# A change to a kernel

A Trainium2 kernel in raw Bass. Each change is traced through the code before it is run; then its result is given, and at the end why.

## The inputs

From the reference program:

~~~python
kernel_name = 'mk_xattn_ffn_d2_seqx_r4_b0ce83'
~~~

The reference program's inputs, by name, type and shape:

~~~text
x: float32 [16, 128, 256]
ctx_768: float32 [16, 128, 192]
L0_xattn_ln1_g: float32 [256]
L0_xattn_ln1_b: float32 [256]
L0_xattn_ln2_g: float32 [192]
L0_xattn_ln2_b: float32 [192]
L0_xattn_Wq: float32 [256, 256]
L0_xattn_bq: float32 [256]
L0_xattn_Wk: float32 [192, 256]
L0_xattn_bk: float32 [256]
L0_xattn_Wv: float32 [192, 256]
L0_xattn_bv: float32 [256]
L0_xattn_Wo: float32 [256, 256]
L0_xattn_bo: float32 [256]
L0_ffn_slot_init: float32 [64, 256]
L0_ffn_slot_scale: float32 [64, 1]
L0_ffn_w1: float32 [128, 512]
L0_ffn_b1: float32 [128]
L0_ffn_w2: float32 [64, 128]
L0_ffn_b2: float32 [64]
L0_ffn_gru_wih: float32 [768, 256]
L0_ffn_gru_whh: float32 [768, 256]
L0_ffn_gru_bih: float32 [768]
L0_ffn_gru_bhh: float32 [768]
L0_ffn_wv: float32 [256, 256]
L0_ffn_bv: float32 [256]
L0_ffn_wo: float32 [256, 256]
L0_ffn_bo: float32 [256]
L0_ffn_tau: float32 [1]
L1_xattn_Wq: float32 [256, 256]
L1_xattn_bq: float32 [256]
L1_xattn_Wk: float32 [192, 256]
L1_xattn_bk: float32 [256]
L1_xattn_Wv: float32 [192, 256]
L1_xattn_bv: float32 [256]
L1_xattn_W1: float32 [256, 512]
L1_xattn_b1: float32 [512]
L1_xattn_W2: float32 [512, 256]
L1_xattn_b2: float32 [256]
L1_ffn_gate_w: float32 [8, 256]
L1_ffn_w13_weight: float32 [8, 1024, 256]
L1_ffn_w2_weight: float32 [8, 256, 512]
~~~

## The kernel

This version passes the check below. Parts that the changes do not touch are left out, as marked.

~~~python
from contextlib import ExitStack
import numpy as np
import concourse.bass as bass
from concourse import mybir
F32 = mybir.dt.float32
ALU = mybir.AluOpType
ACT = mybir.ActivationFunctionType
AXX = mybir.AxisListType.X
P = 128
B, S, D = 16, 128, 256
DC = 192
KD = D // P
GB = 4
GT = GB * S
NG = B // GB
# ... lines 16 to 31 left out
KEEP, KEEP_N = columns([
    ("ident", P), ("ones", P), ("ones_half", 2 * 32), ("head_mask", HT8), ("half_mask", 2),
    ("ln1_g", KD), ("ln1_b", KD), ("ln2_g", KD), ("ln2_b", KD), ("bq", KD), ("bv", KD),
    ("b1", 1), ("bih", 6), ("bhh", 6), ("fbv", KD), ("abq", KD), ("abk", KD), ("ab1", H1 // P), ("row_next", 1), ("hole_row", 1),
# ... lines 36 to 40 left out
FOLD, FOLD_N = columns([
    ("WqT", KD * D), ("WkT", KD * D), ("Wq", KD * D), ("Wo", KD * D), ("WvT", KD * D), ("Wv", KD * D),
    ("whh", KD * 3 * D), ("fwv", KD * D), ("fwoT", KD * D), ("slots", KD * NSLOT),
])
ROWS, ROWS_N = columns([
    ("bo", D), ("slot_scale", NSLOT), ("b2", NSLOT), ("tau", 1), ("fbo", D), ("abv", D), ("ab2", D),
])
def build(nc, x_d, ctx_d, ctxT_d, keep_d, fold_d, rows_d, experts_d, xh_d, out_d):
    with ExitStack() as stack:
# ... lines 50 to 53 left out
        ps = stack.enter_context(nc.psum_tensor("ps", [P, 8, 512], F32))
# ... lines 55 to 65 left out
        def kept(name, t=1):
            at, n = KEEP[name]
            v = keep[:, at:at + n]
            return v.rearrange("p (t n) -> p t n", t=t) if t > 1 else v
        def fold(name, t=KD):
            at, n = FOLD[name]
            return ring[:, at:at + n].rearrange("p (t n) -> p t n", t=t)
        def row(name):
            at, n = ROWS[name]
            return rows[:, at:at + n]
        assert FOLD_N <= 6 * 1024
        ident, ones = kept("ident"), kept("ones")
        qk = sb("qk", [P, KD, D])
        vo = sb("vo", [P, KD, D])
        vo_row = sb("vo_row", [P, D])
        q_col = sb("q_col", [P, KD])
        u_col = sb("u_col", [P, KD])
        w_col = sb("w_col", [P, KD])
        spread = sb("spread", [P, 2 * KD, P])
# ... lines 85 to 91 left out
        fvo_row = sb("fvo_row", [P, D])
        a, b, c, d, e, f, XT0, X0, XH0 = (carve(1024) for _ in range(9))
        KT, Q1, YT = (carve(1024).rearrange("p (t n) -> p t n", t=KD) for _ in range(3))
        X0, XH0 = (v.rearrange("p (t n) -> p t n", t=GB) for v in (X0, XH0))
# ... lines 96 to 103 left out
        C = split(a[:, 0:GB * DC], GB)
# ... lines 105 to 117 left out
        norms = ("xh", "ch", "xh2", "xh3", "xh4")
# ... lines 119 to 122 left out
        mark = sb("mark", [P, 1])
# ... lines 124 to 135 left out
        prob, masked, first, second, picked, sums, sums2, total, place, work = (v.rearrange("p (b e) -> p b e", b=B) for v in spare[:10])
# ... lines 137 to 154 left out
        assert KEEP["aW2"][0] + KEEP["aW2"][1] - at >= 2 * (ROW + D + 2 * INTER)
        XI = [keep[:, at + ROW * n:at + ROW * (n + 1)] for n in range(2)]
        at += 2 * ROW
        XIT = [keep[:, at + D * n:at + D * n + D].rearrange("p (k n) -> p k n", k=KD) for n in range(2)]
        at += 2 * D
        HA = [keep[:, at + INTER * n:at + INTER * n + INTER] for n in range(2)]
        HAT = [keep[:, at + INTER * n:at + INTER * n + INTER].rearrange("p (k n) -> p k n", k=INTER // P) for n in range(2, 4)]
        YO = [spare_ot[:, D * n:D * n + D] for n in range(2)]
        keep_in, fold_in, rows_in = sem("keep_in"), sem("fold_in"), sem("rows_in")
        keep_in2 = sem("keep_in2")
        x_in, c_in, y_in, stored = (sem(t) for t in ("x_in", "c_in", "y_in", "stored"))
        names = ("xh ch ch_pad xT_ps xT cT_ps cT q_ps q v_ps v s_ps nm p pT_ps pT o_ps "
                 "xh2 xT2_ps xT2 h_ps h lg_ps top ex al aT_ps aT si_ps gi gx_ps rz rz_act n_pre n_act sn sv_ps sv fo_ps x2 "
                 "xh3 xb xT3_ps xT3 k_ps k v1_ps v1 q1_ps q1 f_ps f y_ps xh4 xT4_ps xT4 gl_ps gl "
                 "kb sc_ps sub exp pt_ps pt ot_ps ot")
        names += "".join(f" var_{m} rs_{m}" for m in norms)
        s = {n: sem("s_" + n) for n in names.split()}
        fold_ps, fold_ok = sem("fold_ps"), sem("fold_ok")
        v1_zero, half_set = sem("v1_zero"), sem("half_set")
        blank_set, hot_ok, placed = sem("blank_set"), sem("hot_ok"), sem("placed")
        early_in, late_in = ([sem(f"expert_in{n}") for n in range(h * NE // 2, (h + 1) * NE // 2)] for h in range(2))
        weights_ok, weights_in, asked = sem("weights_ok"), sem("weights_in"), sem("asked")
        g_diff, g_exp, picks, counted, routed = (sem(t) for t in ("g_diff", "g_exp", "picks", "counted", "routed"))
        xi_in = [sem(f"xi_in{u}") for u in range(2)]
        xt_ps, xt, gu_ps, silu, act_ok, ha_ps, ha, y_ps, y_ok, picked_ok, no_ok, turns, added = (
            sem("e_" + t) for t in ("xt_ps", "xt", "gu_ps", "silu", "act_ok", "ha_ps", "ha", "y_ps", "y_ok", "picked_ok", "no_ok", "turns", "added"))
        x_g = x_d.rearrange("(g b) p d -> g p b d", b=GB)
        c_g = ctx_d.rearrange("(g b) p d -> g p b d", b=GB)
        x3_g, xh_g = (t.rearrange("(g b) p d -> g p b d", b=GB)
                       for t in (v[0:B * S, 0:D].rearrange("(b p) d -> b p d", b=B) for v in (out_d, xh_d)))
        LAST, UNITS = NG - 1, 2 * GB
        AHEAD = 4
        XT_PS, Y_PS = ps[:, 4, 0:D], [ps[:, 5 + u, 0:D] for u in range(2)]
        def tiles_of(eng, step):
            with eng.Fori(0, (NT - 3) // 2) as m:
                step(2 * m + 1, 1, m)
                step(2 * m + 2, 0, m + 1)
        def bank(k):
            return ps[:, k, :]
        def attend_bank(u):
            return 7 if u < UNITS - 1 else 0
        def halves(k):
            return ps[:, k:k + 2, :].rearrange("p t (h n) -> p (t h) n", h=2)
        block = stack.enter_context(nc.Block())
        @block.sync
# ... lines 200 to 208 stand in the diff
                sp.dma_start(YT, ctxT_d[m]).then_inc(y_in, 16)
            def store(n):
                sp.wait_ge(s["xh4"], n + 1)
                sp.dma_start(x3_g[n], X4[:, :, :]).then_inc(stored, 16)
                sp.dma_start(xh_g[n], XH4[:, :, :]).then_inc(stored, 16)
            rows_of(0, first=True)
            sp.dma_start(keep[:, 0:KEEP_A], keep_d[:, 0:KEEP_A]).then_inc(keep_in, 16)
            sp.dma_start(ring[:, 0:FOLD_N], fold_d).then_inc(fold_in, 16)
            sp.dma_start(rows[:, :], rows_d.partition_broadcast(P)).then_inc(rows_in, 16)
            sp.dma_start(keep[:, KEEP_A:KEEP_N], keep_d[:, KEEP_A:KEEP_N]).then_inc(keep_in2, 16)
            context_of(0, first=True)
            for n in range(NE // 2):
                sp.dma_start(experts[:, n * EXP_N:(n + 1) * EXP_N], experts_d[n]).then_inc(early_in[n], 16)
            with sp.Fori(0, LAST) as n:
                rows_of(n + 1)
                context_of(n + 1)
                store(n)
            sp.wait_ge(s["x2"], NG)
            for n in range(NE // 2):
                if n == NE // 2 - 2:
                    sp.wait_ge(s["q1_ps"], NG)
                if n == NE // 2 - 1:
                    sp.wait_ge(s["sc_ps"], UNITS * NG)
                sp.dma_start(experts[:, (NE // 2 + n) * EXP_N:(NE // 2 + n + 1) * EXP_N], experts_d[NE // 2 + n]).then_inc(late_in[n], 16)
            store(LAST)
            sp.wait_ge(weights_ok, 1)
            sp.dma_start(xh_d[0:B * S, D:ROW].rearrange("(b p) e -> p b e", b=B), prob).then_inc(weights_in, 16)
            sp.wait_ge(added, 16 * NT)
        @block.gpsimd
        def _(pool):
            def root(n, name):
                pool.wait_ge(s["var_" + name], n + 1)
                pool.tensor_tensor(var[name][:, :], var[name][:, :], minus_half[:, :], ALU.pow).then_inc(s["rs_" + name], 1)
            def roots_in(m):
                root(m, "xh")
                pool.memset(CH[:, :, DC:D], 0.0).then_inc(s["ch_pad"], 1)
                root(m, "ch")
            def spread_keys(n, u):
                bb, t = u // 2, u % 2
                if u == 0:
                    pool.wait_ge(s["k"], n + 1)
                if u >= 2:
                    pool.wait_ge(s["sc_ps"], UNITS * n + u - 1)
                pool.tensor_tensor(KB[u % 2], KT[:, t, bb * S:(bb + 1) * S].unsqueeze(1).broadcast_to([P, HT8, S]),
                                   kept("head_mask").unsqueeze(2).broadcast_to([P, HT8, S]), ALU.mult).then_inc(s["kb"], 1)
            def add_bias(n):
                pool.wait_ge(s["xh3"], n + 1)
                pool.tensor_tensor(X1[:, :, :], X1[:, :, :],
                                   row("ab2").unsqueeze(1).broadcast_to([P, GB, D]), ALU.add).then_inc(s["xb"], 1)
            pool.memset(minus_half[:, :], -0.5).then_inc(half_set, 1)
            pool.wait_ge(half_set, 1)
            pool.memset(blank[:, :], 0.0).then_inc(blank_set, 1)
            roots_in(0)
            pool.memset(V1[:, :, :, :], 0.0).then_inc(v1_zero, 1)
            pool.wait_ge(rows_in, 16)
            root(0, "xh2")
            root(0, "xh3")
            with pool.Fori(0, LAST) as n:
                spread_keys(n, 0)
# ... lines 268 to 276 stand in the diff
                root(n + 1, "xh3")
            for u in range(UNITS):
                spread_keys(LAST, u)
            add_bias(LAST)
            root(LAST, "xh4")
            def fetch(t, u):
                if not isinstance(t, int) or t >= 2:
                    pool.wait_ge(picked_ok, t - 1)
                    pool.wait_ge(xt_ps, t - 1)
                    pool.sem_inc(asked, 1)
                pool.indirect_dma_start(out=XI[u], out_offset=None, in_=xh_d,
                                        in_offset=bass.IndirectOffsetOnAxis(ap=row_in[u][:, 0:1], axis=0)).then_inc(xi_in[u], 16)
            def add(t, u):
                pool.wait_ge(y_ok, t + 3)
                if not isinstance(t, int) or t:
                    pool.wait_ge(added, 16 * t)
                pool.wait_ge(no_ok, t + 1)
                pool.sem_inc(turns, 1)
                pool.indirect_dma_start(out=out_d, out_offset=bass.IndirectOffsetOnAxis(ap=row_out[u][:, 0:1], axis=0),
                                        in_=YO[u], in_offset=None, compute_op=ALU.add).then_inc(added, 16)
            pool.wait_ge(stored, 32 * (NG + 1))
            pool.wait_ge(weights_in, 16)
            pool.wait_ge(routed, 1)
            for t in range(AHEAD + 1):
                fetch(t, t % 2)
            add(0, 0)
            with pool.Fori(0, (NT - 1 - AHEAD) // 2) as m:
                for t, u in ((2 * m + AHEAD + 1, 1), (2 * m + AHEAD + 2, 0)):
                    fetch(t, u)
                    add(t - AHEAD, u)
            for t in range(NT - AHEAD, NT):
                add(t, t % 2)
        @block.scalar
        def _(act):
            def rows_turned(m):
                act.wait_ge(s["xT_ps"], m + 1)
                act.copy(xT0, ps[:, 0:2, :]).then_inc(s["xT"], 1)
            def context_turned(m):
                act.wait_ge(s["cT_ps"], m + 1)
                act.copy(CT[:, 0, :], bank(2))
                act.copy(CT[:, 1, :], bank(7)).then_inc(s["cT"], 1)
            def query(m):
                act.wait_ge(s["q_ps"], m + 1)
                for t in range(KD):
                    ins = act.activation(Q[:, t, :], bank(1 + t), ACT.Identity, bias=q_col[:, t:t + 1], scale=kept("ln2_g")[:, t:t + 1])
                ins.then_inc(s["q"], 1)
# ... lines 323 to 392 left out
            act.wait_ge(fold_ok, 2)
# ... lines 394 to 405 left out
            with act.Fori(0, LAST) as n:
# ... lines 407 to 435 left out
            query1(LAST)
            for u in range(UNITS):
                exp1(LAST, u)
                probs1_turned(LAST, u)
            hidden1(LAST)
            rows4_turned(LAST)
# ... lines 442 to 469 left out
        def _(pe):
            def mm(out, pairs):
                for k, (w, m) in enumerate(pairs):
                    ins = pe.matmul(out, w, m, start=(k == 0), stop=(k == len(pairs) - 1))
                return ins
# ... lines 475 to 481 left out
            def turn_x(m):
                pe.wait_ge(s["xh"], m + 1)
                turn_rows(XH0, (0, 1)).then_inc(s["xT_ps"], 1)
# ... lines 485 to 488 left out
            def query(m):
                pe.wait_ge(s["xT"], m + 1)
                pe.wait_ge(s["cT"], m + 1)
                for h in range(KD):
                    ins = mm(bank(1 + h), [(qk[:, k, h * P:(h + 1) * P], xT0[:, k, :]) for k in range(KD)])
                ins.then_inc(s["q_ps"], 1)
            def value(m):
                pe.wait_ge(s["q"], m + 1)
                for t in range(GB):
                    ins = mm(halves(0)[:, t, :], [(CT[:, k, t * S:(t + 1) * S], vo[:, k, :]) for k in range(KD)])
                ins.then_inc(s["v_ps"], 1)
            def score(m):
                pe.wait_ge(s["q"], m + 1)
                for t in range(GB):
                    tok = slice(t * S, (t + 1) * S)
                    ins = mm(bank(2)[:, tok], [(Q[:, k, tok], CT[:, k, tok]) for k in range(KD)])
# ... lines 505 to 510 left out
            def attend(m):
                pe.wait_ge(s["pT"], m + 1)
                pe.wait_ge(s["v"], m + 1)
                for t in range(GB):
                    ins = mm(halves(0)[:, t, :], [(PT[:, t, :], V[:, t, :])])
                ins.then_inc(s["o_ps"], 1)
            def turn_x2(m):
                pe.wait_ge(s["xh2"], m + 1)
                turn_rows(XH0, (2, 0)).then_inc(s["xT2_ps"], 1)
            def hidden(m):
                pe.wait_ge(s["xT2"], m + 1)
                mm(bank(1), [(w1[:, k, :], xT0[:, k, :]) for k in range(KD)]).then_inc(s["h_ps"], 1)
            def logits(m):
                pe.wait_ge(s["h"], m + 1)
                for t in range(GB):
                    ins = mm(bank(2)[:, t * NSLOT:(t + 1) * NSLOT], [(HT[:, t * S:(t + 1) * S], kept("w2"))])
                ins.then_inc(s["lg_ps"], 1)
            def slot_inputs(m):
                pe.wait_ge(s["al"], m + 1)
# ... lines 530 to 532 left out
                for k in range(KD):
                    for t in range(GB):
                        at = (k * GB + t) * NSLOT
                        mm(bank(1)[:, at:at + NSLOT], [(XH0[:, t, k * P:(k + 1) * P], AL[:, t, :])])
                mm(bank(2)[:, 0:GB * NSLOT], [(ones, AL.rearrange("p t n -> p (t n)"))]).then_inc(s["si_ps"], 1)
            def gates(m):
                pe.wait_ge(s["aT"], m + 1)
                pe.wait_ge(s["gi"], m + 1)
                for g, o in enumerate((0, 2, 1)):
                    for h in range(KD):
                        at = (g * KD + h) * P
                        ins = mm(bank(o)[:, h * 256:(h + 1) * 256], [(kept("wih", KD)[:, k, at:at + P], GI[:, k, :]) for k in range(KD)])
                ins.then_inc(s["gx_ps"], 1)
            def slot_values(m):
                pe.wait_ge(s["sn"], m + 1)
                for h in range(2):
                    ins = mm(bank(0)[:, h * D:(h + 1) * D], [(SN[:, k, h * P:(h + 1) * P], fvo[:, k, :]) for k in range(KD)])
                ins.then_inc(s["sv_ps"], 1)
            def slot_outputs(m):
                pe.wait_ge(s["sv"], m + 1)
                for t in range(GB):
                    ins = mm(halves(1)[:, t, :], [(AT[:, t // 2, t % 2, :], SV[:, t // 2, :])])
                ins.then_inc(s["fo_ps"], 1)
            def key(n):
                pe.wait_ge(y_in, 16 * (n + 1))
                for h in range(KD):
                    ins = mm(bank(5 + h), [(kept("aWk", KD)[:, k, h * P:(h + 1) * P], YT[:, k, :]) for k in range(KD)])
# ... lines 560 to 563 left out
            def value1(n):
                pe.wait_ge(s["k"], n + 1)
                for t in range(GB):
                    ins = mm(halves(5)[:, t, :], [(YT[:, k, t * S:(t + 1) * S], kept("aWv", KD)[:, k, :]) for k in range(KD)])
                ins.then_inc(s["v1_ps"], 1)
            def query1(n):
                pe.wait_ge(s["xT3"], n + 1)
                for h in range(KD):
                    ins = mm(bank(3 + h), [(kept("aWq", KD)[:, k, h * P:(h + 1) * P], xT0[:, k, :]) for k in range(KD)])
                ins.then_inc(s["q1_ps"], 1)
            def score1(n, u, at=3, ahead=1):
                bb, t = u // 2, u % 2
                pe.wait_ge(s["kb"], UNITS * n + u + 1)
                if u >= ahead:
                    pe.wait_ge(s["sub"], UNITS * n + u + 1 - ahead)
                elif not u:
                    pe.wait_ge(s["q1"], n + 1)
                for h in range(2):
                    ins = mm(bank(at + h), [(Q1[:, t, bb * S:(bb + 1) * S], KB[u % 2][:, 4 * h:4 * h + 4, :].rearrange("p h n -> p (h n)"))])
                ins.then_inc(s["sc_ps"], 1)
# ... lines 584 to 592 left out
            def attend1(n, u):
                bb, t = u // 2, u % 2
                pe.wait_ge(s["pt"], UNITS * n + u + 1)
                if 0 < u < UNITS - 1:
                    pe.wait_ge(s["ot"], UNITS * n + u)
                for st in range(4):
                    out = ps[32 * st:32 * st + 32, attend_bank(u), :]
                    mm(out[:, 0:S], [(V1[:, bb, o, 32 * (4 * t + st):32 * (4 * t + st) + 32], PQ[u % 2][:, 2 * st + o, :]) for o in range(2)])
                    ins = mm(out[:, S:2 * S], [(kept("ones_half", 2)[:, o, :], PQ[u % 2][:, 2 * st + o, :]) for o in range(2)])
                ins.then_inc(s["ot_ps"], 1)
            def hidden1(n):
                for own in (slice(0, GT - S), slice(GT - S, GT)):
                    pe.wait_ge(s["ot"], UNITS * (n + 1) - (0 if own.stop == GT else 2))
                    for m in range(H1 // P):
                        ins = mm(bank(3 + m)[:, own], [(kept("aW1", KD)[:, k, m * P:(m + 1) * P], OT[:, k, own]) for k in range(KD)])
                        if own.stop == GT:
                            ins.then_inc(s["f_ps"], 1)
            def outputs1(n, half):
                if not half:
                    pe.wait_ge(s["f"], n + 1)
                for t in (2 * half, 2 * half + 1):
                    ins = mm(halves(3)[:, t, :], [(HF[:, k, t * S:(t + 1) * S], kept("aW2", H1 // P)[:, k, :]) for k in range(H1 // P)])
                if half:
                    ins.then_inc(s["y_ps"], 1)
            def turn_x4(n):
                pe.wait_ge(s["xh4"], n + 1)
                turn_rows(XH4, (3, 4)).then_inc(s["xT4_ps"], 1)
            def gate_logits(n):
                pe.wait_ge(s["xT4"], n + 1)
                for t in range(GB):
                    ins = mm(bank(7)[:, t * NE:(t + 1) * NE], [(xT1[:, k, t * S:(t + 1) * S], kept("gate", KD)[:, k, :]) for k in range(KD)])
                ins.then_inc(s["gl_ps"], 1)
            w1 = kept("w1", 4)
            pe.wait_ge(keep_in, 16)
            turn_x(0)
            turn_context(0)
            pe.wait_ge(fold_in, 16)
            WqT, WkT, Wq, Wo, WvT, Wv = (fold(t) for t in ("WqT", "WkT", "Wq", "Wo", "WvT", "Wv"))
            for m in range(KD):
                mm(ps[:, 3, m * D:(m + 1) * D], [(WqT[:, k, m * P:(m + 1) * P], WkT[:, k, :]) for k in range(KD)])
                mm(ps[:, 4, m * D:(m + 1) * D], [(WvT[:, k, m * P:(m + 1) * P], Wo[:, k, :]) for k in range(KD)])
                mm(ps[:, 5, m:m + 1], [(Wq[:, k, m * P:(m + 1) * P], kept("ln1_b")[:, k:k + 1]) for k in range(KD)])
                mm(ps[:, 5, 2 + m:3 + m], [(Wv[:, k, m * P:(m + 1) * P], kept("ln2_b")[:, k:k + 1]) for k in range(KD)])
                ins = mm(ps[:, 6, m * D:(m + 1) * D], [(fold("fwv")[:, k, m * P:(m + 1) * P], fold("fwoT")[:, k, :]) for k in range(KD)])
            ins.then_inc(fold_ps, 1)
            pe.wait_ge(fold_ok, 1)
# ... lines 639 to 649 stand in the diff
                ins = mm(ps[:, 4, m * NSLOT:(m + 1) * NSLOT], [(fold("whh")[:, k, m * P:(m + 1) * P], slots[:, k, :]) for k in range(KD)])
            ins.then_inc(fold_ps, 1)
            turn_probs(0)
            attend(0)
            pe.wait_ge(fold_ok, 3)
            key(0)
            turn_x2(0)
            hidden(0)
            logits(0)
            value1(0)
            slot_inputs(0)
            gates(0)
            slot_values(0)
            slot_outputs(0)
            turn_x3(0)
# ... lines 665 to 672 stand in the diff
                value(n + 1)
                turn_probs1(n, 0)
                score1(n, 2)
                turn_probs1(n, 1)
                attend1(n, 0)
                turn_probs(n + 1)
                score1(n, 3)
                attend(n + 1)
                turn_probs1(n, 2)
                attend1(n, 1)
                score1(n, 4)
                turn_probs1(n, 3)
                attend1(n, 2)
                score1(n, 5)
                turn_probs1(n, 4)
                turn_x2(n + 1)
                attend1(n, 3)
                score1(n, 6)
                turn_probs1(n, 5)
                attend1(n, 4)
                hidden(n + 1)
                score1(n, 7)
                logits(n + 1)
                turn_probs1(n, 6)
                attend1(n, 5)
                turn_probs1(n, 7)
                attend1(n, 6)
                attend1(n, 7)
                hidden1(n)
                slot_inputs(n + 1)
                outputs1(n, 0)
                gates(n + 1)
                outputs1(n, 1)
                key(n + 1)
                slot_values(n + 1)
                slot_outputs(n + 1)
                value1(n + 1)
                turn_x4(n)
                turn_x3(n + 1)
                gate_logits(n)
            query1(LAST)
            score1(LAST, 0, 3, 2)
            for u in range(UNITS):
                if u + 1 < UNITS:
                    score1(LAST, u + 1, 0 if u % 2 == 0 else 3, 2)
                turn_probs1(LAST, u)
                if u:
                    attend1(LAST, u - 1)
            attend1(LAST, UNITS - 1)
            hidden1(LAST)
            outputs1(LAST, 0)
            outputs1(LAST, 1)
            turn_x4(LAST)
            gate_logits(LAST)
            pe.wait_ge(picks, 1)
            flat = picked.rearrange("p b e -> p (b e)")
            mm(ps[:, 0, 0:B * NE], [(kept("upper"), flat)])
            mm(ps[:, 1, 0:B * NE], [(ones, flat)]).then_inc(counted, 1)
# ... lines 731 to 753 left out
                ins.then_inc(gu_ps, 1)
            def turn_act(t, u):
                pe.wait_ge(act_ok, t + 1)
                for k in range(INTER // P):
                    ins = turn(ps[:, 7, k * P:(k + 1) * P], HA[u][:, k * P:(k + 1) * P])
                ins.then_inc(ha_ps, 1)
            def down(t, u):
                at = pe.value_load(e_id[0:1, bass.ds(t, 1)], min_val=0, max_val=NE - 1) * EXP_N
                pe.wait_ge(y_ok, t + 1)
                pe.wait_ge(ha, t + 1)
                for k in range(INTER // P):
                    ins = pe.matmul(Y_PS[u], HAT[u][:, k, :], experts[:, bass.ds(at + 2 * KD * INTER + k * D, D)],
                                    start=(k == 0), stop=(k == INTER // P - 1))
                ins.then_inc(y_ps, 1)
            def step(t, u, half):
                turn_in(t + 2, u, half + 1)
                gate_up(t + 1, 1 - u)
                down(t - 1, 1 - u)
                turn_act(t, u)
            turn_in(0, 0, 0)
            turn_in(1, 1, 0)
            gate_up(0, 0)
            turn_in(2, 0, 1)
            gate_up(1, 1)
            turn_act(0, 0)
            tiles_of(pe, step)
            gate_up(NT - 1, 0)
            down(NT - 3, 0)
            turn_act(NT - 2, 1)
            down(NT - 2, 1)
            turn_act(NT - 1, 0)
            down(NT - 1, 0)
        @block.vector
        def _(dve):
            settle = dve.drain
            def spread_of(src, width, name, scale=1.0, eps=EPS):
                for t in range(GB):
                    dve.bn_stats(stat[name][:, t, :], src[:, t, 0:width])
                settle()
                for t in range(GB):
                    dve.bn_aggr(mv[name][:, t, :], stat[name][:, t, :])
                settle()
                dve.tensor_scalar(var[name][:, :], mv[name][:, :, 1], scale, eps, ALU.mult, ALU.add).then_inc(s["var_" + name], 1)
            def norm(n, src, out, width, name):
                dve.wait_ge(s["rs_" + name], n + 1)
                for t in range(GB):
# ... lines 800 to 811 stand in the diff
                dve.tensor_tensor(V, halves(0), vo_row[:, :].unsqueeze(1).broadcast_to([P, GB, D]), ALU.add).then_inc(s["v"], 1)
            def most(m):
                dve.wait_ge(s["s_ps"], m + 1)
                dve.tensor_reduce(nm[:, :], split(bank(2), GB), AXX, ALU.max)
                settle()
                dve.tensor_scalar(nm[:, :], nm[:, :], -float(D) ** -0.5, None, ALU.mult).then_inc(s["nm"], 1)
            def over_sum(m):
                dve.wait_ge(s["p"], m + 1)
                dve.reciprocal(sm[:, :], sm[:, :])
                settle()
            def add_attention(m):
                dve.wait_ge(s["o_ps"], m + 1)
                for t in range(GB):
                    dve.scalar_tensor_tensor(X0[:, t, :], halves(0)[:, t, :], sm[:, t:t + 1], X0[:, t, :], ALU.mult, ALU.add)
            def top(m):
                dve.wait_ge(s["lg_ps"], m + 1)
                dve.tensor_tensor(LG, split(bank(2)[:, 0:GB * NSLOT], GB), row("b2").unsqueeze(1).broadcast_to([P, GB, NSLOT]), ALU.add)
                settle()
                for t in range(GB):
                    dve.max(m8[:, t, :], LG[:, t, :])
                settle()
                for t in range(GB):
                    dve.match_replace(LK[:, t, :], m8[:, t, :], LG[:, t, :], NEG)
                dve.tensor_scalar(nm[:, :], m8[:, :, 0], inv_tau[:, 0:1], -1.0, ALU.mult, ALU.mult).then_inc(s["top"], 1)
                settle()
                dve.tensor_tensor(MK, LK, LG, ALU.is_lt)
            def shares(m):
                settle()
                dve.wait_ge(s["ex"], m + 1)
                dve.tensor_tensor(EX, EX, MK, ALU.mult)
                settle()
                dve.tensor_reduce(sm[:, :], EX, AXX, ALU.add)
                settle()
                dve.reciprocal(sm[:, :], sm[:, :])
                settle()
                dve.tensor_tensor(AL, EX, sm[:, :].unsqueeze(2).broadcast_to([P, GB, NSLOT]), ALU.mult).then_inc(s["al"], 1)
            def slot_inputs(m):
                dve.wait_ge(s["si_ps"], m + 1)
                dve.tensor_scalar(RW, bank(2)[:, 0:256], 1e-8, None, ALU.add)
                settle()
                dve.reciprocal(RW, RW)
                settle()
                dve.tensor_tensor(GI, split(bank(1), KD), RW.unsqueeze(1).broadcast_to([P, KD, 256]), ALU.mult).then_inc(s["gi"], 1)
            def per_batch(v):
                return v.rearrange("p (t n) -> p t n", t=GB)
# ... lines 857 to 865 left out
            def candidate(m):
                dve.wait_ge(s["rz_act"], m + 1)
                for k in range(KD):
                    dve.tensor_tensor(per_batch(NN[:, k, :]), per_batch(RZ[:, 0, k * 256:(k + 1) * 256]), for_batches(gh[:, 4 + k, :]), ALU.mult)
                settle()
                dve.tensor_tensor(NN, NN, split(bank(1), KD), ALU.add).then_inc(s["n_pre"], 1)
            def new_slots(m):
# ... lines 873 to 876 left out
                dve.tensor_tensor(DF, DF, split(RZ[:, 1, :], KD), ALU.mult)
                settle()
                dve.tensor_tensor(SN, DF, NN, ALU.add).then_inc(s["sn"], 1)
            def slot_values(m):
                dve.wait_ge(s["sv_ps"], m + 1)
                dve.tensor_tensor(SV, split(bank(0), 2), fvo_row[:, :].unsqueeze(1).broadcast_to([P, 2, D]), ALU.add).then_inc(s["sv"], 1)
            def add_slots(m):
                dve.wait_ge(s["fo_ps"], m + 1)
                dve.tensor_tensor(X1[:, :, :], X0, halves(1), ALU.add).then_inc(s["x2"], 1)
            def value1(n):
                dve.wait_ge(s["v1_ps"], n + 1)
                dve.wait_ge(v1_zero, 1)
                for t in range(GB):
                    for o in range(2):
                        half = lambda v: v.rearrange("p (h n) -> p h n", n=32)[:, :, o * HD:(o + 1) * HD]
                        ins = dve.tensor_tensor(half(V1[:, t, o, :]), half(halves(5)[:, t, :]), half(row("abv")), ALU.add)
                ins.then_inc(s["v1"], 1)
            def shift(n, u, at=3):
                sc = ps[:, at:at + 2, :].rearrange("p t (h n) -> p (t h) n", h=4)
                dve.wait_ge(s["sc_ps"], UNITS * n + u + 1)
                dve.tensor_reduce(mx[u % 2][:, :], sc, AXX, ALU.max)
                settle()
                if u >= 2:
                    dve.wait_ge(s["pt_ps"], UNITS * n + u - 1)
                dve.tensor_tensor(PP[u % 2], sc, mx[u % 2][:, :].unsqueeze(2).broadcast_to([P, HT8, S]), ALU.subtract).then_inc(s["sub"], 1)
            def divide(n, u):
                bb, t = u // 2, u % 2
                dve.wait_ge(s["ot_ps"], UNITS * n + u + 1)
                o = attend_bank(u)
                dve.reciprocal(rc[u % 2][:, :], bank(o)[:, S:2 * S])
                settle()
                dve.tensor_tensor(OT[:, t, bb * S:(bb + 1) * S], bank(o)[:, 0:S], rc[u % 2][:, :], ALU.mult).then_inc(s["ot"], 1)
            def add_outputs(n):
                dve.wait_ge(s["xb"], n + 1)
                dve.wait_ge(stored, 32 * (n + 1))
                dve.wait_ge(s["y_ps"], n + 1)
                dve.tensor_tensor(X4[:, :, :], X1[:, :, :], halves(3), ALU.add)
            def gate_logits(n):
                dve.wait_ge(s["gl_ps"], n + 1)
                dve.tensor_copy(gl[:, bass.ds(n * GB, GB), :], split(bank(7)[:, 0:GB * NE], GB)).then_inc(s["gl"], 1)
            norm_in(0)
            dve.wait_ge(rows_in, 16)
            dve.wait_ge(fold_in, 16)
            dve.wait_ge(keep_in, 16)
            dve.tensor_tensor(slots[:, :, :], fold("slots"), row("slot_scale").unsqueeze(1).broadcast_to([P, KD, NSLOT]), ALU.mult)
            dve.tensor_scalar(inv_tau[:, :], row("tau"), -1.0, None, ALU.mult)
            dve.tensor_copy(b_rz[:, :], kept("bhh"))
            settle()
            dve.tensor_tensor(inv_tau[:, :], inv_tau[:, :], row("tau"), ALU.max)
            settle()
            dve.tensor_scalar(inv_tau[:, :], inv_tau[:, :], 0.1, None, ALU.add)
            settle()
            dve.tensor_reduce(slot_mean[:, :], slots[:, :, :], AXX, ALU.add)
            dve.reciprocal(inv_tau[:, :], inv_tau[:, :])
            dve.tensor_tensor(b_rz[:, 0:4], b_rz[:, 0:4], kept("bih")[:, 0:4], ALU.add)
# ... lines 932 to 959 stand in the diff
            dve.tensor_copy(mark[:, :], w_col[:, 0:1]).then_inc(fold_ok, 1)
            over_sum(0)
            add_attention(0)
            settle()
            spread_of(X0, D, "xh2")
            norm(0, X0, XH0, D, "xh2")
            top(0)
            shares(0)
            slot_inputs(0)
            gates(0)
            candidate(0)
# ... lines 971 to 982 stand in the diff
                value(n + 1)
                shift(n, 2)
                divide(n, 0)
                over_sum(n + 1)
                shift(n, 3)
                add_attention(n + 1)
                divide(n, 1)
                settle()
                spread_of(X0, D, "xh2")
                shift(n, 4)
                norm(n + 1, X0, XH0, D, "xh2")
                divide(n, 2)
                shift(n, 5)
                divide(n, 3)
                shift(n, 6)
                divide(n, 4)
                shift(n, 7)
                top(n + 1)
                divide(n, 5)
                divide(n, 6)
                divide(n, 7)
                shares(n + 1)
                slot_inputs(n + 1)
                gates(n + 1)
                candidate(n + 1)
                new_slots(n + 1)
                add_outputs(n)
                slot_values(n + 1)
                settle()
                spread_of(X4, D, "xh4")
                add_slots(n + 1)
                settle()
# ... lines 1015 to 1022 stand in the diff
                    divide(LAST, u - 2)
            divide(LAST, UNITS - 2)
            divide(LAST, UNITS - 1)
            add_outputs(LAST)
            settle()
            spread_of(X4, D, "xh4")
            norm(LAST, X4, XH4, D, "xh4")
            gate_logits(LAST)
            settle()
            def over(v, n):
                return v.unsqueeze(2).broadcast_to([P, B, n])
            def ranks(v, n, before, out):
                one, two_ = (t[:, 0:B * n * n].rearrange("p (b e o) -> p b e o", b=B, e=n) for t in (cmp1, cmp2))
                other, own = v.unsqueeze(2).broadcast_to([P, B, n, n]), v.unsqueeze(3).broadcast_to([P, B, n, n])
                dve.tensor_tensor(one, other, own, ALU.is_gt)
                dve.tensor_tensor(two_, other, own, ALU.is_equal)
                settle()
                dve.tensor_tensor(two_, two_, kept(before, n).unsqueeze(1).broadcast_to([P, B, n, n]), ALU.mult)
                settle()
                dve.tensor_tensor(one, one, two_, ALU.add)
                settle()
                dve.tensor_reduce(out, one, AXX, ALU.add)
                settle()
            dve.tensor_reduce(g_max, gl[:, :, :], AXX, ALU.max)
            settle()
            dve.tensor_tensor(prob, gl[:, :, :], over(g_max, NE), ALU.subtract).then_inc(g_diff, 1)
            dve.wait_ge(g_exp, 1)
            dve.tensor_reduce(g_max, prob, AXX, ALU.add)
            settle()
            dve.reciprocal(g_max, g_max)
            settle()
            dve.tensor_tensor(prob, prob, over(g_max, NE), ALU.mult)
            settle()
            in_groups = lambda v: v.rearrange("p b (g e) -> p b g e", g=NGRP)
            dve.tensor_reduce(g_top, in_groups(prob), AXX, ALU.max)
            settle()
            ranks(g_top, NGRP, "before_group", r4)
            dve.tensor_scalar(g_ok, r4, float(NPICK), None, ALU.is_lt)
            settle()
            dve.tensor_tensor(in_groups(masked), in_groups(prob), g_ok.unsqueeze(3).broadcast_to([P, B, NGRP, NE // NGRP]), ALU.mult)
            settle()
            ranks(masked, NE, "before_expert", work)
            dve.tensor_scalar(picked, work, float(NPICK), None, ALU.is_lt).then_inc(picks, 1)
            dve.tensor_scalar(first, work, 0.0, None, ALU.is_equal)
            dve.tensor_scalar(second, work, 1.0, None, ALU.is_equal)
            settle()
            dve.tensor_tensor(prob, masked, picked, ALU.mult)
# ... lines 1070 to 1074 left out
            dve.tensor_tensor(prob, prob, over(w_sum, NE), ALU.mult).then_inc(weights_ok, 1)
# ... lines 1076 to 1091 left out
            dve.tensor_tensor(c88, kept("before_expert", NE), n_tiles.unsqueeze(1).broadcast_to([P, NE, NE]), ALU.mult)
# ... lines 1093 to 1096 left out
            dve.tensor_scalar(t_off, t_off, float(P), None, ALU.mult)
# ... lines 1098 to 1109 left out
            for k, which in enumerate((first, second)):
                dve.tensor_tensor(work, place, which, ALU.mult)
# ... lines 1112 to 1126 left out
            dve.tensor_scalar(hot_tile[:, :, 0, :], one_hot, kept("row_next"), None, ALU.mult)
            for k in range(NPICK):
                of_k = slice(k * B, (k + 1) * B)
                dve.tensor_tensor(hot_tile[:, of_k, 1, :], one_hot[:, of_k, :], kept("tile_start").unsqueeze(2).broadcast_to([P, B, NT]), ALU.mult)
# ... lines 1131 to 1138 left out
            dve.tensor_scalar(hole, ps[:, 2, 0:NT], 0.0, kept("hole_row"), ALU.is_equal, ALU.mult)
# ... lines 1140 to 1147 left out
            dve.tensor_copy(mark[:, :], w_sum[:, 0:1]).then_inc(routed, 1)
            def pick(t, u, half):
                dve.wait_ge(xi_in[u], 16 * (half + 1))
                dve.tensor_tensor(row_w8[u][:, :], tile_hot[:, bass.ds(t, 1), :].rearrange("p t e -> p (t e)"), XI[u][:, D:ROW], ALU.mult)
# ... lines 1152 to 1154 left out
            def gated(t, u):
                dve.wait_ge(silu, t + 1)
                dve.wait_ge(picked_ok, t + 1)
                dve.scalar_tensor_tensor(HA[u], HA[u], row_w[u][:, 0:1], ps[:, 2 * u + 1, :], ALU.mult, ALU.mult).then_inc(act_ok, 1)
# ... lines 1159 to 1195 left out
def kernel(**inputs):
# ... lines 1197 to 1204 left out
    keep = packed(KEEP, KEEP_N, {
        "ident": np.eye(P, dtype=np.float32), "ones": np.ones((P, P), np.float32), "ones_half": half,
        "head_mask": np.kron(np.eye(HT8, dtype=np.float32), np.ones((HD, 1), np.float32)),
        "half_mask": np.kron(np.eye(2, dtype=np.float32), np.ones((NSLOT, 1), np.float32)),
# ... lines 1209 to 1211 left out
        "upper": np.triu(np.ones((P, P), np.float32), 1),
        "before_group": np.tile(np.tril(np.ones((NGRP, NGRP), np.float32), -1).reshape(1, -1), (P, 1)),
        "before_expert": np.tile(np.tril(np.ones((NE, NE), np.float32), -1).reshape(1, -1), (P, 1)),
# ... lines 1215 to 1219 left out
        "bq": col(A("bq")), "bv": col(A("bv")), "b1": col(Fn("b1")), "bih": col(Fn("gru_bih")), "bhh": col(Fn("gru_bhh")),
        "fbv": col(Fn("bv")), "abq": col(L("bq")), "abk": col(L("bk")), "ab1": col(L("b1")),
    })
    fold = packed(FOLD, FOLD_N, {
        "WqT": tiles(A("Wq").T), "WkT": tiles(wide(A("Wk").T, D)), "Wq": tiles(A("Wq")), "Wo": tiles(A("Wo")),
        "WvT": tiles(wide(A("Wv").T, D)), "Wv": tiles(A("Wv")), "whh": tiles(Fn("gru_whh").T),
        "fwv": tiles(Fn("wv")), "fwoT": tiles(Fn("wo").T), "slots": tiles(Fn("slot_init").T),
    })
    rows = np.zeros((ROWS_N,), np.float32)
    for name, a in (("bo", A("bo")), ("slot_scale", Fn("slot_scale")), ("b2", Fn("b2")), ("tau", Fn("tau")),
                    ("fbo", Fn("bo")), ("abv", L("bv")), ("ab2", L("b2"))):
# ... lines 1231 to 1237 left out
    arrays = {"x": v["x"], "ctx": ctx, "ctxT": ctxT, "keep": keep, "fold": fold, "rows": rows, "experts": experts}
# ... lines 1239 to 1250 left out
~~~

## The check

Each version is built for the chip and then run in the instruction-level simulator with its race detector on. The run must end, and the outputs must be finite and agree with the reference within bounds. A version can fail by a data race, a semaphore race, a deadlock, NaN or inf, wrong values, a read of memory that it has not written, or a refusal by the build. The simulator fills memory that was never written with NaN and refuses most reads of bytes that still belong to an earlier tile. The race detector takes semaphore waits and drains, with what follows from them, as order. Queue order serves between TensorE's matmuls and transposes, except in the row-tile case below; on another engine it does not order a compute instruction's write after an earlier compute instruction's read, whatever the distance. It also counts as data races, when nothing orders them, two engines on one PSUM bank and 32-partition quadrant, reads included; two matmuls from different row tiles of one tiling mode into one bank and quadrant; and two Pool instructions in which different Q7 cores both read or both write the same 16 partitions, the cores being counted from each operand's start partition. A wait on an engine's compute instruction covers its earlier compute instructions. Most reads of SBUF or PSUM bytes last written under another tensor's name are refused, padding included.

## Change 1, to the kernel above

~~~diff
--- before.py
+++ after.py
@@ -200,9 +200,11 @@
         def _(sp):
             def rows_of(m, first=False):
                 if not first:
+                    sp.wait_ge(s["al"], m)
+                sp.dma_start(C, c_g[m]).then_inc(c_in, 16)
+                if not first:
                     sp.wait_ge(s["x2"], m)
                 sp.dma_start(X0, x_g[m]).then_inc(x_in, 16)
-                sp.dma_start(C, c_g[m]).then_inc(c_in, 16)
             def context_of(m, first=False):
                 if not first:
                     sp.wait_ge(s["v1_ps"], m)
@@ -268,9 +270,9 @@
                 roots_in(n + 1)
                 for u in range(1, 5):
                     spread_keys(n, u)
-                root(n + 1, "xh2")
                 spread_keys(n, 5)
                 spread_keys(n, 6)
+                root(n + 1, "xh2")
                 spread_keys(n, 7)
                 add_bias(n)
                 root(n, "xh4")
@@ -639,11 +641,12 @@
             pe.wait_ge(s["cT"], 1)
             for m in range(KD):
                 mm(ps[:, 7, m:m + 1], [(WkT[:, k, m * P:(m + 1) * P], u_col[:, k:k + 1]) for k in range(KD)])
-            mm(ps[:, 3, 0:D], [(spread[:, k, :], Wo[:, k, :]) for k in range(KD)]).then_inc(fold_ps, 1)
+            mm(ps[:, 0, 0:D], [(spread[:, k, :], Wo[:, k, :]) for k in range(KD)]).then_inc(fold_ps, 1)
+            pe.wait_ge(fold_ok, 2)
             query(0)
             pe.wait_ge(keep_in2, 16)
             mm(ps[:, 6, 0:1], [(w1[:, 2 + k, :], slot_mean[:, k:k + 1]) for k in range(KD)])
-            mm(ps[:, 5, 0:D], [(spread[:, 2 + k, :], fold("fwoT")[:, k, :]) for k in range(KD)]).then_inc(fold_ps, 1)
+            mm(ps[:, 3, 0:D], [(spread[:, 2 + k, :], fold("fwoT")[:, k, :]) for k in range(KD)]).then_inc(fold_ps, 1)
             value(0)
             score(0)
             for m in range(6):
@@ -665,8 +668,8 @@
             with pe.Fori(0, LAST) as n:
                 query1(n)
                 turn_x(n + 1)
+                score1(n, 0)
                 turn_context(n + 1)
-                score1(n, 0)
                 query(n + 1)
                 score1(n, 1)
                 score(n + 1)
@@ -800,12 +803,13 @@
                     ins = dve.tensor_scalar(out[:, t, 0:width], src[:, t, 0:width], mv[name][:, t, 0:1], var[name][:, t:t + 1],
                                             ALU.subtract, ALU.mult)
                 ins.then_inc(s[name], 1)
-            def norm_in(m):
+            def norm_in(m, between=lambda: None):
                 dve.wait_ge(x_in, 16 * (m + 1))
                 spread_of(X0, D, "xh", 1.0 + EPS, EPS * EPS)
+                between()
+                norm(m, X0, XH0, D, "xh")
                 dve.wait_ge(c_in, 16 * (m + 1))
                 spread_of(C, DC, "ch")
-                norm(m, X0, XH0, D, "xh")
                 norm(m, C, CH, DC, "ch")
             def value(m):
                 dve.wait_ge(s["v_ps"], m + 1)
@@ -932,28 +936,28 @@
             settle()
             dve.tensor_scalar(slot_mean[:, :], slot_mean[:, :], 1.0 / NSLOT, None, ALU.mult)
             dve.wait_ge(fold_ps, 1)
+            dve.tensor_tensor(u_col[:, :], ps[:, 5, 0:KD], kept("bq"), ALU.add)
+            dve.tensor_tensor(w_col[:, :], ps[:, 5, 2:2 + KD], kept("bv"), ALU.add)
+            settle()
+            for k in range(KD):
+                dve.tensor_scalar(spread[:, k, :], ones, w_col[:, k:k + 1], None, ALU.mult)
+                dve.tensor_scalar(spread[:, 2 + k, :], ones, kept("fbv")[:, k:k + 1], None, ALU.mult)
+            settle()
+            dve.tensor_copy(mark[:, :], w_col[:, 0:1]).then_inc(fold_ok, 1)
             for m in range(KD):
                 dve.tensor_scalar(qk[:, m, :], ps[:, 3, m * D:(m + 1) * D], kept("ln1_g")[:, m:m + 1], None, ALU.mult)
                 dve.tensor_scalar(vo[:, m, :], ps[:, 4, m * D:(m + 1) * D], kept("ln2_g")[:, m:m + 1], None, ALU.mult)
             dve.tensor_copy(fvo[:, :, :], split(ps[:, 6, :], KD))
-            dve.tensor_tensor(u_col[:, :], ps[:, 5, 0:KD], kept("bq"), ALU.add)
-            dve.tensor_tensor(w_col[:, :], ps[:, 5, 2:2 + KD], kept("bv"), ALU.add)
-            settle()
-            for k in range(KD):
-                dve.tensor_scalar(spread[:, k, :], ones, w_col[:, k:k + 1], None, ALU.mult)
-                dve.tensor_scalar(spread[:, 2 + k, :], ones, kept("fbv")[:, k:k + 1], None, ALU.mult)
-            settle()
-            dve.tensor_copy(mark[:, :], w_col[:, 0:1]).then_inc(fold_ok, 1)
             dve.wait_ge(fold_ps, 2)
             dve.tensor_tensor(q_col[:, :], ps[:, 7, 0:KD], kept("ln2_g"), ALU.mult)
-            dve.tensor_tensor(vo_row[:, :], ps[:, 3, 0:D], row("bo"), ALU.add)
+            dve.tensor_tensor(vo_row[:, :], ps[:, 0, 0:D], row("bo"), ALU.add)
             settle()
             dve.tensor_copy(mark[:, :], w_col[:, 0:1]).then_inc(fold_ok, 1)
             value(0)
             most(0)
             dve.wait_ge(fold_ps, 4)
             dve.tensor_tensor(b1_col[:, :], ps[:, 6, 0:1], kept("b1"), ALU.add)
-            dve.tensor_tensor(fvo_row[:, :], ps[:, 5, 0:D], row("fbo"), ALU.add)
+            dve.tensor_tensor(fvo_row[:, :], ps[:, 3, 0:D], row("fbo"), ALU.add)
             dve.tensor_tensor(gh[:, :, :], ps[:, 4, 0:6 * NSLOT].rearrange("p (m n) -> p m n", m=6),
                               b_rz[:, :].unsqueeze(2).broadcast_to([P, 6, NSLOT]), ALU.add)
             settle()
@@ -971,12 +975,11 @@
             new_slots(0)
             slot_values(0)
             add_slots(0)
-            value1(0)
             settle()
             spread_of(X1, D, "xh3")
             norm(0, X1, XH3, D, "xh3")
             with dve.Fori(0, LAST) as n:
-                norm_in(n + 1)
+                norm_in(n + 1, lambda: value1(n))
                 shift(n, 0)
                 shift(n, 1)
                 most(n + 1)
@@ -1015,8 +1018,8 @@
                 spread_of(X1, D, "xh3")
                 norm(n, X4, XH4, D, "xh4")
                 norm(n + 1, X1, XH3, D, "xh3")
-                value1(n + 1)
                 gate_logits(n)
+            value1(LAST)
             for u in range(UNITS):
                 shift(LAST, u, 0 if u % 2 else 3)
                 if u >= 2:
~~~

### Trace

1. Hunks in order.
- sync `rows_of`: the C load moves ahead of the X0 load and waits `al >= m` instead of `x2 >= m`. It touches C in block `a`, `c_in` and `x_in`.
- gpsimd: `root(n+1,"xh2")` moves behind `spread_keys(n,5)` and `(n,6)`. It touches var xh2 and KB.
- tensor prologue: the Wo row fold goes from bank 3 to bank 0, `wait fold_ok 2` is added, and the fwoT fold goes from bank 5 to bank 3.
- tensor loop: `score1(n,0)` (banks 3, 4) moves before `turn_context(n+1)`.
- vector `norm_in`: it gains a callback, and the XH0 norm precedes the `c_in` wait.
- vector prologue: u_col, w_col, spread and the first `fold_ok` precede the qk, vo and fvo copies; the row reads follow the new banks.
- vector: `value1` moves from after the xh3 norm into `norm_in(n+1)`, with `value1(LAST)` after the loop.

2. C load. Trip n=0 runs `rows_of(1)`: `al >= 1`, C, then `x2 >= 1`, X0. The last printed reader of old C is `norm(0, C, CH, ...)`, which precedes `shares(0)` on vector, and `shares` ends with `.then_inc(s["al"], 1)`. C itself is therefore free. Are other views carved in `a` still live after `al`? Lines 105 to 117 are left out. If LG, LK, EX or MK sit there, their last use is no later than the AL product that carries `al`. If RW, GI, RZ, NN or SV do, the DMA would race with them. The printed text does not settle this.

3. `c_in`: load m+1 is issued after `al >= m+1`, which follows the vector wait `16*(m+1)`. Two C loads are never in flight on that count together. The same holds for `x_in` through `x2`. The last trip, n=LAST-1, waits `al >= LAST`, which `shares(LAST-1)` on vector supplies. No cycle arises, since `shares` needs no C of the next group.

4. Pool move, with 8 units per trip. `spread_keys(n,5)` waits `sc_ps >= 8n+4` and `(n,6)` waits `8n+5`. The latter is met by `score1(n,4)`. Can `score1(n,4)` depend on the delayed xh2 root? It needs `kb >= 8n+5` (u=4, already issued) and `sub >= 8n+4` from `shift(n,3)`. Tensor instructions before it are `attend(n+1)`, `turn_probs1(n,2)` and `attend1(n,1)`, the last waiting `ot >= 8n+1` from `divide(n,0)`. On vector all of these precede `norm(n+1,...,"xh2")`, and `shift(n,4)` precedes it too. The root then runs and vector goes on. `spread_keys(n,7)` waits `8n+6`, from `score1(n,5)`. On tensor that comes before `turn_x2`; it needs `sub >= 8n+5` from `shift(n,4)`, and the `attend1(n,2)` ahead of it needs `ot` from `divide(n,1)`. Both precede the norm. The order is acyclic.

5. First fold signal. After `fold_ps 1` vector reads bank 5 into u_col and w_col, settles, writes spread, settles, and increments `fold_ok` to 1. Tensor then reads u_col and spread: both are drained. `slot_mean` was written earlier and is covered. Banks 3, 4 and 6 are still being read by vector while tensor writes banks 7 and 0, which are different banks.

6. Bank 0: `turn_x(0)` left XH0 transposed in banks 0 and 1, and scalar's `rows_turned(0)` reads them through `ps[:, 0:2, :]`. Does anything order that read before the new `mm(ps[:, 0, 0:D], ...)`? The printed wait is `pe.wait_ge(s["cT"], 1)`. A wait on an engine's compute instruction covers its earlier compute instructions, so it closes if scalar runs `rows_turned(0)` before `context_turned(0)`. Their calls are left out; tensor turns X first, so the matching order is the likely one. Bank 7 is covered by the same wait.

7. `pe.wait_ge(fold_ok, 2)`: vector reaches it after `fold_ps 2`, which the bank 0 matmul already gave, so there is no deadlock. The drain before it covers the qk, vo and fvo writes and the reads of banks 3, 4, 6, 7 and 0. `query(0)` reads qk afterwards; the bank 6, bank 3 and bank 4 matmuls and `value(0)` into banks 0 and 1 also follow.

8. Bank 3 now holds the fwoT row until vector passes `fold_ps 4` and reads `ps[:, 3, 0:D]`. Tensor meanwhile runs value (0, 1), score (2), `turn_probs(0)` and attend (0, 1). The bank of `turn_probs` is left out. In the loop it runs while banks 3 and 4 carry scores, bank 7 carries attend1 output and banks 0 and 1 carry value, so bank 2 fits. Key waits `fold_ok 3`. The next printed writer of bank 3 is `query1(0)`, far later. vo_row is read from bank 0 and fvo_row from bank 3, matching the writers. `mark` is rewritten only after drains.

9. `score1(n,0)` earlier: it waits `kb >= 8n+1` and `q1 >= n+1`. Pool's `spread_keys(n,0)` needs only `k`. Scalar gives `q1` from `query1(n)`. A deadlock needs scalar to place `context_turned(n+1)` ahead of `query1(n)`. Lines 407 to 435 are left out, though tensor issues query1 first. Banks 3 and 4 do not meet 2 and 7, and `score1(n,1)` still waits for `sub`.

10. `norm_in`: `spread_of` drains after `bn_aggr`, and `norm` waits `rs_xh` from Pool before reading var, so removing the C statistics from between loses no drain. Pool's order is root xh, CH pad, root ch; vector gives var_xh, consumes rs_xh, then gives var_ch. That order matches. XH0's old reader, `slot_inputs` on tensor, was waited for through `si_ps`.

11. `value1(n)` now sits after `var_xh`. Its source is banks 5 and 6. Which tensor write could overwrite them first? In trip n: query1 3, 4; turn_x 0, 1; score1 3, 4; turn_context 2, 7; query 1, 2; score 2; value 0, 1. `turn_probs1(n,0)` comes next, and it needs scalar's exponent of `shift(n,0)`, whose `sub` follows `value1(n)` on vector. This closes banks 5 and 6 and also V1 for `attend1`. V1's old readers ended before `divide(n-1,7)`, with drains since.

12. `turn_x3(n+1)` lies between tensor `value1(n+1)` and `gate_logits(n)`, and its body is left out. Were it to wait `v1`, vector would stand at `gate_logits(n)` waiting for `gl_ps` and both would stop. Were it to use banks 5 and 6 without that wait, it would race. Old vector code already signalled xh3 before `value1(n+1)`, and banks 0, 1 and 2 are free once `add_slots` has run, so neither is needed.

13. Last group: `value1(LAST)` follows `gate_logits(LAST-1)` and precedes `shift(LAST,0)`. `v1_ps` is already NG. Tensor's scores use banks 3, 4 and 0, 1, and `turn_probs1(LAST,0)` again follows `sub`. Count of `v1`: LAST in the loop plus one, NG as before.

14. Weighing: no printed line yields a fault. The riskiest new access is the C DMA after `al`, closed against C's and EX's printed readers by `.then_inc(s["al"], 1)`; the rest of block `a` is unseen. Next is the bank 0 fold, closed by the `cT` wait if scalar's order matches. A pass is expected; a data race on `a` is the main alternative.

Verdict before the run: it passes the check (chance of passing: 80 in 100).

### Result

The version passed the check.

## Why change 1 passed

A near version failed with a data race:

~~~text
RaceCondition: Single-core race (core 0)
READ(qk) without proper synchronization with prior op WRITE(qk) which is DVE instruction #43, but this READ is only synchronized with DVE instructions through #42.
Prior Instruction I-2147 : DVE TensorScalarPtr out=[dt.float32@qk_set:[[512, 128], [1, 256]]] in=[dt.float32@ps_set+1536:[[4096, 128], [1, 256]], dt.float32@keep_set+330:[[6517, 128], [1, 1]]] op0=AluOpType.mult reverse0=False op1=AluOpType.bypass reverse1=False apply_transpose=False is_tensor_scalar_addr=False is_scalar_tensor_tensor=False is_tensor_tensor_scan=False negate_second_output=False 
[cut]
~~~

From that version to this one:

~~~diff
--- before.py
+++ after.py
@@ -643,4 +643,5 @@
                 mm(ps[:, 7, m:m + 1], [(WkT[:, k, m * P:(m + 1) * P], u_col[:, k:k + 1]) for k in range(KD)])
             mm(ps[:, 0, 0:D], [(spread[:, k, :], Wo[:, k, :]) for k in range(KD)]).then_inc(fold_ps, 1)
+            pe.wait_ge(fold_ok, 2)
             query(0)
             pe.wait_ge(keep_in2, 16)
~~~

The place that could most easily have broken is the early `fold_ok`. Vector now gives the first increment after `w_col` and `spread`, before it writes `qk`, `vo` and `fvo`. Tensor's `pe.wait_ge(fold_ok, 1)` therefore no longer covers the `qk` writes that `query(0)` reads.

The line that keeps it right is the second `pe.wait_ge(fold_ok, 2)`, placed before `query(0)`. The second increment stands on vector after those writes and a `settle()`, so the wait covers them.

The near version lacks only that line. Its message names the pair: a READ(qk) against the WRITE(qk) of DVE instruction #43, synchronized only through #42. The write shown reads the PSUM tensor and `keep`, as `dve.tensor_scalar(qk[:, m, :], ps[:, 3, ...], kept("ln1_g")...)` does. That #42 is the `mark` copy carrying the first `fold_ok`, and #43 the first `qk` write, is likely: they are neighbours in the new order.

In the old order the `qk` writes preceded the first `fold_ok`, which protected the read. The deciding rule, from the check's text and the message, is that a wait on an engine's compute instruction covers that instruction and its earlier compute instructions, but not its later ones. There is no cycle: vector needs `fold_ps` 2 for the second increment, and the bank 0 matmul gives it before the wait.

The trace in hindsight. The forecast was right. Step 7 decided it: the wait for 2 covers the `qk`, `vo` and `fvo` writes, and `fold_ps` 2 is given beforehand.

Step 7 did not say that the moved first signal made this wait necessary, and step 14 ranked the C load and the bank 0 fold above it; the near version shows `qk` as a place that breaks.

Step 1 is inexact on `value1`: only the loop's `value1(n + 1)` stood after the xh3 norm, while the prologue's `value1(0)` stood before the xh3 statistics. The verdict does not turn on this. Steps 2, 6, 8, 9 and 12 rested on left-out lines: the views in block `a`, scalar's order, the bank of `turn_probs`, and the body of `turn_x3`. The pass settles these doubts for the simulator only; on a chip they are not run.

To carry over. When a semaphore increment is moved ahead of writes it used to follow, list every reader of those writes on the waiting engine and check that each stands behind a wait for a later increment.
